# A change to a kernel

A Trainium2 kernel in raw Bass. Each change is traced through the code before it is run; then its result is given, and at the end why.

## The inputs

From the reference program:

~~~python
kernel_name = 'mk_seq_postln_d2_jaxref_r8_d3d2a6'
~~~

The reference program's inputs, by name, type and shape:

~~~text
L0_attn_x: float32 [2, 512, 512]
L0_attn_w_qkv: float32 [512, 768]
L0_attn_w_o: float32 [512, 512]
L0_ffn_bases: int8 [4, 512, 512]
L0_ffn_alphas: float32 [4, 512, 1]
L1_attn_in_proj_w: float32 [18560, 512]
L1_attn_conv_w: float32 [10240, 1, 4]
L1_attn_conv_b: float32 [10240]
L1_attn_dt_bias: float32 [128]
L1_attn_A_log: float32 [128]
L1_attn_D: float32 [128]
L1_attn_norm_w: float32 [8192]
L1_attn_out_w: float32 [512, 8192]
L1_ffn_base_W: float32 [512, 512]
L1_ffn_gate_W: float32 [28, 512]
L1_ffn_lora_A: float32 [28, 8, 512]
L1_ffn_lora_B: float32 [28, 512, 8]
~~~

## The kernel

This version passes the check below. Parts that the changes do not touch are left out, as marked.

~~~python
from contextlib import ExitStack
import numpy as np
import concourse.bass as bass
from concourse import mybir
F32 = mybir.dt.float32
F32R = mybir.dt.float32r
BF16 = mybir.dt.bfloat16
I8 = mybir.dt.int8
U32 = mybir.dt.uint32
ALU = mybir.AluOpType
ACT = mybir.ActivationFunctionType
AX_X = mybir.AxisListType.X
P = 128
SEQS, SEQ, DIM = 2, 512, 512
CHUNKS = SEQS * SEQ // P
CPS = SEQ // P
KT = DIM // P
EPS = 1e-5
HEADS, KV_HEADS, HD = 32, 8, 16
REP = HEADS // KV_HEADS
GROUP_COLS = (REP + 2) * HD
SCALE = HD ** -0.5
MASKED = -1e30
QUANT = 4
SSM_HEADS, HEAD_P, STATE, GROUPS, TAPS = 128, 64, 128, 8, 4
INNER = SSM_HEADS * HEAD_P
UNIT_HEADS = SSM_HEADS // GROUPS // 2
UNIT = UNIT_HEADS * HEAD_P
UT = UNIT // P
GROUP_W = INNER // GROUPS
STEPS = 2 * CHUNKS
SMALL = UT * (TAPS + 1) + UT
EXPERTS, RANK = 28, 8
LORA = EXPERTS * RANK
LORA_SCALE = 16 / RANK
SIDE = EXPERTS + LORA
class Named:
    def __init__(self, nc, ctx):
        self.nc, self.ctx = nc, ctx
    def sb(self, name, shape, dt=F32):
        return self.ctx.enter_context(self.nc.sbuf_tensor(name, shape, dt))
    def ps(self, name, shape, dt=F32):
        return self.ctx.enter_context(self.nc.psum_tensor(name, shape, dt))
    def sem(self, name):
        return self.ctx.enter_context(self.nc.semaphore(name))
def wait(eng, sem, value):
    if not (isinstance(value, int) and value <= 0):
        eng.wait_ge(sem, value)
def over(ap, n):
    p, a = ap.shape
    return ap.unsqueeze(2).to_broadcast([p, a, n])
def attention(nc, d, keep):
# ... lines 53 to 61 stand in the diff
        alphas = n.sb("alphas", [P, QUANT, DIM])
        wtmp = n.sb("wtmp", [P, DIM])
        ident_b = n.sb("ident_b", [P, P], BF16)
        mask_b = n.sb("mask_b", [P, P], BF16)
        prod = n.sb("rope_prod", [P, 4, CPS, REP + 1, HD // 2])
# ... lines 67 to 107 stand in the diff
                for b in range(SEQS):
                    sp.dma_start(xT[:, :, b * SEQ:(b + 1) * SEQ],
                                 d["xT"].rearrange("(k p) t -> p k t", p=P)[:, :, b * SEQ:(b + 1) * SEQ]).then_inc(in_x[b], 16)
                    if b == 0:
                        sp.dma_start(wqkv[:], d["wqkv"].rearrange("(k p) n -> p k n", p=P)).then_inc(in_w, 16)
                sp.dma_start(cos[:], d["cos"]).then_inc(in_tab, 16)
                sp.dma_start(sin[:], d["sin"]).then_inc(in_tab, 16)
                sp.dma_start(bases[:], d["bases"].rearrange("(k p) q o -> p k q o", p=P)).then_inc(in_q, 16)
                sp.dma_start(alphas[:].rearrange("p q o -> p (q o)"),
                             d["alphas"].to_broadcast([P, QUANT * DIM])).then_inc(in_q, 16)
            @block.tensor
            def _(pe):
                pe.wait_ge(in_w, 16)
                width = KV_HEADS * GROUP_COLS
                for c in range(CHUNKS):
                    if c % CPS == 0:
                        pe.wait_ge(in_x[c // CPS], 16)
                    if c >= 2:
# ... lines 126 to 226 stand in the diff
                done = 0
                for k in range(KT):
                    for q in range(QUANT):
                        dst = wq_t[:, k] if q == 0 else wtmp[:]
                        if done:
                            dve.wait_ge(weight, done)
                        dve.tensor_tensor(dst, alphas[:, q], bases[:, k, q], ALU.mult).then_inc(weight, 1)
                        done += 1
                        if q:
# ... lines 236 to 282 stand in the diff
                pool.memset(mask_b[:], 0.0).then_inc(consts, 1)
                pool.memset(one[:], 1.0).then_inc(consts, 1)
                pool.wait_ge(consts, 3)
                pool.affine_select(out=ident[:], in_=ident[:], compare_op=ALU.not_equal, fill=1.0, base=0,
# ... lines 287 to 334 stand in the diff
        attn, ident, wq_t, acc, xT = keep["attn"], keep["ident"], keep["wq_t"], keep["acc"], keep["xT"]
        cumT, dtT, lastB = keep["cumT"], keep["dtT"], keep["lastB"]
        x0 = n.sb("x0", [P, CHUNKS, DIM])
        wo = n.sb("w_o", [P, KT, DIM])
        x1 = n.sb("x1", [P, CHUNKS, DIM])
        aT = n.sb("srcT", [P, 2, KT, P])
        stats = n.sb("ln_stats", [P, 2, nc.vector.BN_STATS_DIM])
        mv = n.sb("ln_mv", [P, 2 * CHUNKS, 2])
        ve = n.sb("ln_ve", [P, 2 * CHUNKS])
        rstd = n.sb("ln_rstd", [P, 2 * CHUNKS])
        neg_half = n.sb("neg_half", [P, 1])
        w_dt = n.sb("w_dt", [P, KT, SSM_HEADS])
        head_small = n.sb("head_small", [P, 4])
        dt = n.sb("dt", [P, SEQS * SEQ])
        dabs = n.sb("dt_abs", [P, SEQS * SEQ])
        cum = n.sb("cum", [P, SEQS * SEQ])
        ones = n.sb("ones", [P, P])
        pT = n.ps("pT2", [P, 2, 512])
        pM = n.ps("pM2", [P, 2, 512])
        pD = n.ps("pD2", [P, 2, 512])
        in_x0, in_wo, in_dt, in_head = n.sem("in_x0"), n.sem("in_wo"), n.sem("in_dt"), n.sem("in_head")
        const2 = n.sem("const2")
        flipped, flip_out, mm_done, sum_done = n.sem("flipped"), n.sem("flip_out"), n.sem("mm_done"), n.sem("sum_done")
        stats_done, var_done, rstd_done, norm_done = n.sem("stats_done"), n.sem("var_done"), n.sem("rstd_done"), n.sem("norm2_done")
        dt_done, soft, scan = n.sem("dt_done"), n.sem("softplus_steps"), n.sem("decay_steps")
        th_done, th_out, to_dram, last_in = n.sem("th_done"), n.sem("th_out"), n.sem("to_dram"), n.sem("last_in")
        def source(stage, c, k):
            if stage == 0:
                b, cc = divmod(c, CPS)
                kv = b * KV_HEADS + 2 * k
                return attn[:, cc, kv:kv + 2, :].rearrange("p h n -> p (h n)")
            return (x1 if stage == 1 else acc)[:, c, k * P:(k + 1) * P]
        with nc.Block() as block:
            @block.sync
            def _(sp):
# ... lines 370 to 382 left out
                sp.dma_start(lastB[:].rearrange("p c h -> p (c h)"),
                             keep["last_dram"].rearrange("a c h -> a (c h)").to_broadcast([P, CHUNKS * SSM_HEADS])
# ... lines 385 to 387 left out
            def _(pe):
                fills = 0
                def flip(stage, c):
                    nonlocal fills
                    if stage:
                        pe.wait_ge(norm_done, (stage - 1) * CHUNKS + c + 1)
                    wait(pe, flip_out, fills - 1)
                    for k in range(KT):
                        last = pe.transpose(pT[:, fills % 2, k * P:(k + 1) * P], source(stage, c, k), ident[:])
                    last.then_inc(flipped, 1)
                    fills += 1
                def product(stage, c):
                    i = stage * CHUNKS + c
                    pe.wait_ge(flip_out, i + 1)
                    wait(pe, sum_done, i - 1)
                    w = wo if stage == 0 else wq_t
                    for k in range(KT):
                        last = pe.matmul(pM[:, i % 2], aT[:, i % 2, k], w[:, k], start=k == 0, stop=k == KT - 1)
                    last.then_inc(mm_done, 1)
# ... lines 407 to 417 left out
                for b in range(SEQS):
                    for k in range(KT):
                        last = pe.matmul(pD[:, b], w_dt[:, k], xT[:, k, b * SEQ:(b + 1) * SEQ],
                                         start=k == 0, stop=k == KT - 1)
                    last.then_inc(dt_done, 1)
                pe.wait_ge(scan, CHUNKS + 1)
                for i in range(2 * CHUNKS):
# ... lines 425 to 429 left out
                    src = (dt if i < CHUNKS else cum)[:, c * P:(c + 1) * P]
                    pe.transpose(pT[:, i % 2, 0:P], src, ident[:]).then_inc(th_done, 1)
            @block.scalar
            def _(act):
                for i in range(3 * CHUNKS):
                    act.wait_ge(flipped, i + 1)
                    src = pT[:, i % 2].rearrange("p (k t) -> p k t", k=KT)
                    if i < 2 * CHUNKS:
                        wait(act, mm_done, i - 1)
                        dst = aT[:, i % 2]
                    else:
                        c = i - 2 * CHUNKS
                        dst = xT[:, :, c * P:(c + 1) * P]
                    act.activation(dst, src, ACT.Copy).then_inc(flip_out, 1)
                act.wait_ge(in_head, 16)
                act.wait_ge(dt_done, SEQS)
                both = pD[:].rearrange("p b t -> p (b t)")
                act.activation(dt[:], both, ACT.Identity, bias=head_small[:, 0:1]).then_inc(soft, 1)
# ... lines 448 to 450 left out
                act.activation(dabs[:], dabs[:], ACT.Exp, scale=-1.0).then_inc(soft, 1)
                act.wait_ge(soft, 3)
                act.activation(dabs[:], dabs[:], ACT.Ln, bias=1.0).then_inc(soft, 1)
                act.activation(head_small[:, 2:3], head_small[:, 1:2], ACT.Exp).then_inc(soft, 1)
                for i in range(2 * CHUNKS):
                    act.wait_ge(th_done, i + 1)
                    act.activation((dtT if i < CHUNKS else cumT)[:, i % CHUNKS], pT[:, i % 2, 0:P],
                                   ACT.Copy).then_inc(th_out, 1)
            @block.vector
            def _(dve):
# ... lines 461 to 463 left out
                def residual(i):
                    stage, c = divmod(i, CHUNKS)
                    dst, res = (x1, x0) if stage == 0 else (acc, x1)
                    dve.wait_ge(mm_done, i + 1)
                    wait(dve, norm_done, i - CHUNKS + 1)
                    dve.tensor_tensor(dst[:, c], pM[:, i % 2], res[:, c], ALU.add).then_inc(sum_done, 1)
                    dve.wait_ge(sum_done, i + 1)
                    dve.bn_stats(stats[:, i % 2], dst[:, c]).then_inc(stats_done, 1)
# ... lines 472 to 474 left out
                    dve.tensor_scalar(ve[:, i:i + 1], mv[:, i, 1:2], EPS, None, ALU.add).then_inc(var_done, 1)
                def norm(i):
                    stage, c = divmod(i, CHUNKS)
                    dst = x1 if stage == 0 else acc
                    dve.wait_ge(rstd_done, i + 1)
                    dve.tensor_scalar(dst[:, c], dst[:, c], mv[:, i, 0:1], rstd[:, i:i + 1],
                                      ALU.subtract, ALU.mult).then_inc(norm_done, 1)
# ... lines 482 to 489 left out
                dve.scalar_tensor_tensor(dt[:], dt[:], 0.0, dabs[:], ALU.max, ALU.add).then_inc(scan, 1)
                dve.wait_ge(scan, 1)
                dve.tensor_scalar(dabs[:], dt[:], head_small[:, 2:3], -1.0, ALU.mult, ALU.mult).then_inc(stats_done, 1)
                dve.wait_ge(stats_done, 4 * CHUNKS + 1)
                dve.wait_ge(const2, 2)
                for c in range(CHUNKS):
                    cols = slice(c * P, (c + 1) * P)
                    dve.tensor_tensor_scan(cum[:, cols], ones[:], dabs[:, cols], 0.0, ALU.mult, ALU.add).then_inc(scan, 1)
# ... lines 498 to 503 left out
class Plan:
# ... lines 505 to 518 left out
    def events(self, g, k, last):
        fill = len(self.first) + self.fills * g + sum(len(e) for e in self.steps[:k])
        conv = len(self.first) + self.convs * g + sum(e[0] != "cb" for ev in self.steps[:k] for e in ev)
        out = []
        for e in self.steps[k]:
            if not (last and k >= CHUNKS + CPS):
                out.append((e, fill, conv))
            fill = fill + 1
            conv = conv + (e[0] != "cb")
        return out
    def emptied(self, g, k, i, sems):
        flat = [(kk, x) for kk, ev in enumerate(self.steps) for x in ev]
        p = sum(len(e) for e in self.steps[:k]) + i - 2
        if p < 0 and isinstance(g, int) and g == 0:
# ... lines 533 to 539 left out
    def parity(self, k, i):
        assert self.fills % 2 == 0
        return (len(self.first) + sum(len(e) for e in self.steps[:k]) + i) % 2
    def conv_parity(self, k, e):
        assert self.convs % 2 == 0
        at = [x for ev in self.steps[:k] for x in ev if x[0] != "cb"]
        return (len(self.first) + len(at) + [x for x in self.steps[k] if x[0] != "cb"].index(e)) % 2
    def ready(self, g, k, event):
        if isinstance(g, int) and g == 0 and k < 0:
            return self.first.index(event) + 1
# ... lines 550 to 552 left out
        flat = [(kk, x) for kk, ev in enumerate(self.steps) for x in ev if x[0] != "cb"]
        return count + flat.index((k, event)) + 1
PLAN = Plan()
def mixer(nc, d, keep):
    with ExitStack() as ctx:
        n = Named(nc, ctx)
        ident, acc, xT, cumT, dtT, lastB = (keep[k] for k in ("ident", "acc", "xT", "cumT", "dtT", "lastB"))
# ... lines 560 to 566 left out
        X = n.sb("x_channels", [P, UT, SEQS * SEQ])
        BC = n.sb("bc_channels", [P, 2, SEQS * SEQ])
# ... lines 569 to 574 left out
        exps = n.sb("group_exps", [P, 3, CHUNKS, 2 * UNIT_HEADS])
# ... lines 576 to 579 left out
        conv = n.sb("conv", [P, 2, SEQ])
# ... lines 581 to 594 left out
        both = n.sb("both_out", [P, DIM])
        p_gate, p_mix = n.ps("p_gate", [P, 512]), n.ps("p_mix", [P, 2, 512])
        p_out, p_intra, p_inter = n.ps("p_out", [P, 512]), n.ps("p_intra", [P, 512]), n.ps("p_inter", [P, 512])
        p_state, p_flip = n.ps("p_state", [P, 512]), n.ps("p_flip", [P, 512])
# ... lines 599 to 605 left out
        arg_done, exp_done, decay_done = n.sem("arg_done"), n.sem("decay_exp_done"), n.sem("decay_done")
# ... lines 607 to 622 left out
        PER_HALF = SEQS * (CPS - 1)
# ... lines 624 to 629 left out
        def flip_index(g, k, back):
            s = step(g, k)
            if back:
                return 2 * s + (1 if isinstance(s, int) and s == GROUPS * STEPS - 1 else 2)
            return 0 if isinstance(s, int) and s == 0 else 2 * s - 1
        def groups(eng, body):
            body(0, True, False)
            with eng.Fori(1, GROUPS - 1) as g:
                body(g, False, False)
            body(GROUPS - 1, False, True)
        def at(ap, g, ahead=0):
            i = g + ahead
            sub = ap[i:i + 1] if isinstance(i, int) else ap[bass.ds(i, 1)]
            return sub if len(sub.shape) == 2 else sub.rearrange("a p n -> (a p) n")
        with nc.Block() as block:
            @block.sync
            def _(sp):
                def gate_out(g, ahead, half):
                    sp.dma_start(wg[:, half].rearrange("p k n -> p (k n)"),
                                 at(d["w_gate"][:, half], g, ahead)).then_inc(in_gate[half], 16)
                    sp.dma_start(wo[:, half].rearrange("p k n -> p (k n)"),
                                 at(d["w_out"][:, half], g, ahead)).then_inc(in_out[half], 16)
                def channels(g, ahead, half):
                    sp.dma_start(wx[:, half].rearrange("p j k n -> p (j k n)"),
                                 at(d["w_x"][:, half], g, ahead)).then_inc(in_x[half], 16)
                    sp.dma_start(small[:, half], at(d["unit_small"][:, half], g, ahead)).then_inc(in_x[half], 16)
                def b_and_c(g, ahead):
                    sp.dma_start(wbc[:].rearrange("p j k n -> p (j k n)"), at(d["w_bc"], g, ahead)).then_inc(in_bc, 16)
                    sp.dma_start(small_bc[:].rearrange("p j n -> p (j n)"), at(d["bc_small"], g, ahead)).then_inc(in_bc, 16)
# ... lines 659 to 665 left out
                sp.dma_start(dB[:], d["skip"].to_broadcast([P, SSM_HEADS])).then_inc(in_skip, 16)
# ... lines 667 to 670 left out
                def group(g, first, last):
                    for k in range(STEPS):
                        half, c = divmod(k, CHUNKS)
                        s = step(g, k)
                        if c == 1:
                            wait(sp, out_done, s - 1)
# ... lines 677 to 691 left out
            def _(pe):
                freed = {"taps": taps, "cb": cb_done}
                def project(event, bank, half):
                    kind, j, b = event
                    w = wx[:, half, j] if kind == "x" else wbc[:, j]
                    for k in range(KT):
                        last = pe.matmul(p_mix[:, bank], w[:, k], xT[:, k, b * SEQ:(b + 1) * SEQ],
                                         start=k == 0, stop=k == KT - 1)
                    last.then_inc(mix_done, 1)
                pe.wait_ge(in_x[0], 32)
                for i, e in enumerate(PLAN.first):
                    if i == len(PLAN.first) - 3:
                        pe.wait_ge(in_bc, 32)
                    wait(pe, taps, (TAPS - 1) * (i - 1))
                    project(e, i % 2, 0)
                def flip_y(g, k):
# ... lines 708 to 710 left out
                    for j in range(UT):
                        last = pe.transpose(p_flip[:, j * P:(j + 1) * P], y[:, k % 2, j * P:(j + 1) * P], ident[:])
                    last.then_inc(flip_done, 1)
                def project_out(g, k):
# ... lines 715 to 718 left out
                    wait(pe, out_free, s)
                    for j in range(UT):
                        last = pe.matmul(p_out[:], yT[:, k % 2, j], wo[:, half, j], start=j == 0, stop=j == UT - 1)
                    last.then_inc(out_done, 1)
                def group(g, first, last):
                    for k in range(STEPS):
# ... lines 725 to 733 left out
                        wait(pe, flip_out, fi)
# ... lines 735 to 737 left out
                        if half == 0:
                            e, fill, _ = events[0]
                            bank = PLAN.parity(k, 0)
# ... lines 741 to 787 left out
            def _(act):
                def taps_of(event, half):
                    kind, j, _ = event
# ... lines 791 to 793 left out
                def last_tap(event, fill, index, bank, par, half):
# ... lines 795 to 797 left out
                    act.activation(conv[:, par], p_mix[:, bank], ACT.Identity, bias=w[:, TAPS:TAPS + 1],
                                   scale=w[:, TAPS - 1:TAPS]).then_inc(tap_first, 1)
                def activate(event, index, par):
                    kind, j, b = event
                    cols = slice(b * SEQ, (b + 1) * SEQ)
                    dst = X[:, j, cols] if kind == "x" else BC[:, j, cols]
# ... lines 804 to 812 left out
                def empty_y(g, k):
# ... lines 814 to 818 left out
                    act.activation(squares[:], y[:, k % 2], ACT.Square,
                                   accum_out=ssq[:, k // CHUNKS, k % CHUNKS:k % CHUNKS + 1]).then_inc(sq_done, 1)
# ... lines 821 to 858 left out
            def _(dve):
                dve.memset(neg_half[:], -0.5).then_inc(const3, 1)
                def run_taps(event, index, bank, par, half):
                    kind, j, _ = event
# ... lines 863 to 901 left out
                def group(g, first, last):
                    wait(dve, decay_done, step(g, 0))
                    wait(dve, xskip_done, step(g, 0))
                    if isinstance(g, int):
                        heads = slice(g * 2 * UNIT_HEADS, (g + 1) * 2 * UNIT_HEADS)
                    else:
                        heads = bass.ds(g * (2 * UNIT_HEADS), 2 * UNIT_HEADS)
# ... lines 909 to 1020 left out
        ident, x3 = keep["ident"], keep["acc"]
# ... lines 1022 to 1029 left out
        xT = n.sb("x3T", [P, 2, KT, P])
        side = n.sb("side", [P, 2, SIDE])
        top = n.sb("top8", [P, 2, 8])
# ... lines 1033 to 1038 left out
        pT = n.ps("pT4", [P, 2, 512])
        pB = n.ps("pB4", [P, 2, 512])
        pS = n.ps("pS4", [P, 2, 512])
# ... lines 1042 to 1109 left out
                def empty(c):
                    act.wait_ge(flipped, c + 1)
                    wait(act, base_done, c - 1)
                    act.activation(xT[:, c % 2], pT[:, c % 2].rearrange("p (k t) -> p k t", k=KT), ACT.Copy).then_inc(flip_out, 1)
                    act.wait_ge(side_done, c + 1)
                    wait(act, h_done, c - 1)
                    act.activation(side[:, c % 2], pS[:, c % 2, 0:SIDE], ACT.Copy).then_inc(side_out, 1)
                    act.wait_ge(pick_steps, PICK * c + 4)
                    act.activation(pick[:, c % 2, 3:4], pick[:, c % 2, 2:3], ACT.Exp).then_inc(gap_exp, 1)
# ... lines 1119 to 1190 left out
            "ident": n.sb("ident", [P, P]),
# ... lines 1192 to 1195 left out
            "xT": n.sb("xT", [P, KT, SEQS * SEQ]),
# ... lines 1197 to 1202 left out
            keep["attn"] = n0.sb("attn", [P, CPS, SEQS * KV_HEADS, REP * HD])
# ... lines 1204 to 1259 left out
~~~

## The check

Each version is built for the chip and then run in the instruction-level simulator with its race detector on. The run must end, and the outputs must be finite and agree with the reference within bounds. A version can fail by a data race, a semaphore race, a deadlock, NaN or inf, wrong values, a read of memory that it has not written, or a refusal by the build. The simulator fills memory that was never written with NaN and refuses most reads of bytes that still belong to an earlier tile.

## Change 1, to the kernel above

~~~diff
--- before.py
+++ after.py
@@ -53,9 +53,12 @@
     with ExitStack() as ctx:
         n = Named(nc, ctx)
         attn, ident, wq_t = keep["attn"], keep["ident"], keep["wq_t"]
+        ITS = SEQS * KV_HEADS
+        ROWS = 4 * HD
+        MAX_AT = 3 * HD
         xT = n.sb("xT0", [P, KT, SEQS * SEQ])
         wqkv = n.sb("wqkv", [P, KT, KV_HEADS * GROUP_COLS])
-        qkv = n.sb("qkv", [P, SEQS * KV_HEADS, CPS, GROUP_COLS])
+        qkv = n.sb("qkv", [P, ITS, CPS, GROUP_COLS])
         cos = n.sb("cos", [P, CPS, HD // 2])
         sin = n.sb("sin", [P, CPS, HD // 2])
         bases = n.sb("bases", [P, KT, QUANT, DIM], I8)
@@ -67,41 +70,67 @@
         one = n.sb("one", [P, 2, HD])
         q_rot = n.sb("q_rot", [P, CPS, REP, HD])
         k_rot = n.sb("k_rot", [P, CPS, HD])
-        qs = n.sb("q_split", [P, 2, CPS, REP, 2, 2, HD], F32R)
-        ks = n.sb("k_split", [P, 2, CPS, 4, 2, HD], F32R)
-        vs = n.sb("v_static", [P, 2, CPS, HD])
-        qT = n.sb("qT", [P, 2, REP // 2, SEQ], F32R)
+        qs = n.sb("q_split", [P, 2, CPS, REP, ROWS], F32R)
+        ks = n.sb("k_split", [P, 2, CPS, 2, ROWS], F32R)
+        vs = n.sb("v_one", [P, 2, CPS, HD + 1])
+        qT = n.sb("qT", [P, REP // 2, SEQ], F32R)
+        qmT = n.sb("qmT", [P, REP // 2, SEQ], F32R)
         kT = n.sb("kT", [P, 2, SEQ], F32R)
-        probs = n.sb("probs", [P, REP, SEQ])
-        probsT = n.sb("probsT", [P, 2, SEQ])
-        top = n.sb("row_max", [P, 2 * CPS, REP])
-        ntop = n.sb("neg_max", [P, 2 * CPS, REP])
-        total = n.sb("row_sum", [P, 2 * CPS, REP])
-        inv = n.sb("inv_sum", [P, 2 * CPS, REP])
-        pS = n.ps("pS", [P, REP, 512])
-        pT = n.ps("pT", [P, 2, 512])
-        pO = n.ps("pO", [P, 2, 512])
+        WIDE = P * CPS * (CPS + 1) // 2
+        probsT = n.sb("probsT", [P, 2, WIDE])
+        top = n.sb("row_max", [P, CPS, REP])
+        inv = n.sb("inv_sum", [P, CPS * REP])
+        pF = n.ps("pF", [P, 4, 512])
+        pK = n.ps("pK", [P, 3, 512])
+        pO = n.ps("pO", [P, 512])
         in_x = [n.sem(f"in_x{b}") for b in range(SEQS)]
         in_w, in_tab, in_q = n.sem("in_w"), n.sem("in_tab"), n.sem("in_q")
         consts, weight = n.sem("consts"), n.sem("weight_steps")
         proj_done, proj_out = n.sem("proj_done"), n.sem("proj_out")
         rope = n.sem("rope_steps")
-        s_done, max_done, nmax_done, exp_done = n.sem("s_done"), n.sem("max_done"), n.sem("nmax_done"), n.sem("exp_done")
-        t_done, t_act, t_dve = n.sem("t_done"), n.sem("t_evac_act"), n.sem("t_evac_dve")
-        pv_done, inv_done, norm_done = n.sem("pv_done"), n.sem("inv_done"), n.sem("norm_done")
-        ROPE = 13
-        FILLS = 3 + CPS * REP
-        PAIR = 2
-        def evac_of(fill):
-            if fill < 3:
-                return "dve", fill + 1
-            unit = fill - 3
-            return ("act", unit // 2 + 1) if unit % 2 == 0 else ("dve", 3 + unit // 2 + 1)
-        def wait_evac(eng, it, fill):
-            if fill < 0:
-                it, fill = it - 1, fill + FILLS
-            who, nth = evac_of(fill)
-            wait(eng, t_act if who == "act" else t_dve, it * (8 if who == "act" else 11) + nth)
+        rows_done = n.sem("rows_done")
+        f_done, f_act, f_dve = n.sem("fill_done"), n.sem("fill_out_act"), n.sem("fill_out_dve")
+        max_high, max_done = n.sem("max_high"), n.sem("max_done")
+        k_done, exp_done, pv_done = n.sem("key_scores"), n.sem("exp_done"), n.sem("pv_done")
+        inv_done, norm_done = n.sem("inv_done"), n.sem("norm_done")
+        ROPE = 14
+        UNITS = [(0, (0, 2, 1, 3)), (1, (0, 2)), (1, (1, 3))] + [(qc, (r,)) for qc in (2, 3) for r in range(REP)]
+        AHEAD = [("q", 0), ("q", 1), ("k", 0)] + [("max", u) for u in range(len(UNITS))]
+        BODY = [("q", 0), ("qm", 0), ("q", 1), ("qm", 1), ("k", 0)] + AHEAD[3:]
+        HEADS_K = REP * 3
+        assert len(BODY) % 4 == 0 and HEADS_K % 3 == 0
+        def bank(what):
+            return (len(AHEAD) + BODY.index(what)) % 4
+        def filled(it, what):
+            if isinstance(it, int) and it < 0:
+                return AHEAD.index(what) + 1
+            if isinstance(it, int) and it == ITS - 1:
+                return len(AHEAD) + len(BODY) * it + what[1] + 1
+            return len(AHEAD) + len(BODY) * it + BODY.index(what) + 1
+        def out_of(it, what):
+            if what[0] == "qm":
+                return f_act, it * 2 + what[1] + 1
+            return f_dve, (it + 1) * len(AHEAD) + AHEAD.index(what) + 1
+        def claimed(it, what):
+            p = BODY.index(what) - 4
+            if p < 0:
+                it, p = it - 1, p + len(BODY)
+                if isinstance(it, int) and it < 0:
+                    return out_of(-1, AHEAD[p - (len(BODY) - len(AHEAD))])
+            return out_of(it, BODY[p])
+        def bodies(eng, body):
+            for par in range(2):
+                body(par, par)
+            with eng.Fori(1, ITS // 2 - 1) as pair:
+                for par in range(2):
+                    body(pair * 2 + par, par)
+            for par in range(2):
+                body(ITS - 2 + par, par)
+        def more(it):
+            return not (isinstance(it, int) and it == ITS - 1)
+        def k_units(r):
+            return [[(0, 0)], [(1, 0), (3, 3 * P)], [(2, 0)]]
+        BLOCK_AT = {0: 0, 1: 512, 3: 512 + 3 * P, 2: 1024}
         with nc.Block() as block:
             @block.sync
             def _(sp):
@@ -126,101 +155,126 @@
                         pe.wait_ge(proj_out, c - 1)
                     for lo, hi in ((0, 512), (512, width)):
                         for k in range(KT):
-                            last = pe.matmul(pS[:, 2 * (c % 2) + lo // 512, 0:hi - lo], xT[:, k, c * P:(c + 1) * P],
+                            last = pe.matmul(pF[:, 2 * (c % 2) + lo // 512, 0:hi - lo], xT[:, k, c * P:(c + 1) * P],
                                              wqkv[:, k, lo:hi], start=k == 0, stop=k == KT - 1)
                     last.then_inc(proj_done, 1)
                 pe.wait_ge(proj_out, CHUNKS)
-                pe.wait_ge(consts, 6)
-                def pair_of_heads(pair):
-                    for par in range(PAIR):
-                        it = pair * PAIR + par
-                        def fill(i):
-                            wait_evac(pe, it, i - 2)
-                            return pT[:, (par * FILLS + i) % 2]
-                        def scores(qc, r):
-                            half = slice(64 * (r % 2), 64 * (r % 2) + 64)
-                            if r == 0 and qc == 0:
-                                wait_evac(pe, it, 2)
-                            if qc:
-                                pe.wait_ge(exp_done, it * CPS * REP + (qc - 1) * REP + r + 1)
-                            pe.matmul(pS[:, r, 0:(qc + 1) * P], qT[half, par, r // 2, qc * P:(qc + 1) * P],
-                                      kT[half, par, 0:(qc + 1) * P], start=True, stop=False)
-                            pe.matmul(pS[:, r, qc * P:(qc + 1) * P], ident_b[:], mask_b[:],
-                                      start=False, stop=True).then_inc(s_done, 1)
-                        def flip_probs(qc, r):
-                            pe.wait_ge(exp_done, it * CPS * REP + qc * REP + r + 1)
-                            bank = fill(3 + qc * REP + r)
-                            for j in range(qc + 1):
-                                last = pe.transpose(bank[:, j * P:(j + 1) * P], probs[:, r, j * P:(j + 1) * P], ident[:])
-                            last.then_inc(t_done, 1)
-                        def values(qc, r):
-                            wait_evac(pe, it, 3 + qc * REP + r)
-                            if r == 0:
-                                wait(pe, norm_done, it * CPS + qc - 1)
-                            for j in range(qc + 1):
-                                last = pe.matmul(pO[:, qc % 2, r * HD:(r + 1) * HD],
-                                                 probsT[:, (qc * REP + r) % 2, j * P:(j + 1) * P],
-                                                 vs[:, par, j, :], start=j == 0, stop=j == qc)
-                            last.then_inc(pv_done, 1)
-                        pe.wait_ge(rope, it * ROPE + ROPE)
-                        for j in range(REP // 2):
-                            bank = fill(j)
-                            for c in range(CPS):
-                                src = qs[:, par, c, 2 * j:2 * j + 2].rearrange("p h s u e -> p (h s u e)")
-                                last = pe.transpose(bank[:, c * P:(c + 1) * P], src.bitcast(F32), ident[:])
-                            last.then_inc(t_done, 1)
-                        bank = fill(2)
-                        for c in range(CPS):
-                            src = ks[:, par, c].rearrange("p u s e -> p (u s e)")
-                            last = pe.transpose(bank[:, c * P:(c + 1) * P], src.bitcast(F32), ident[:])
-                        last.then_inc(t_done, 1)
-                        for r in range(REP):
-                            scores(0, r)
-                        for qc in range(CPS):
-                            for r in range(REP):
-                                flip_probs(qc, r)
-                                if qc + 1 < CPS:
-                                    scores(qc + 1, r)
-                                if r:
-                                    values(qc, r - 1)
-                            values(qc, REP - 1)
-                pair_of_heads(0)
-                with pe.Fori(1, SEQS * KV_HEADS // PAIR) as pair:
-                    pair_of_heads(pair)
+                pe.wait_ge(consts, 10)
+                def flip_q(b, par, j):
+                    for c in range(CPS):
+                        src = qs[:, par, c, 2 * j:2 * j + 2].rearrange("p h n -> p (h n)")
+                        last = pe.transpose(pF[:, b, c * P:(c + 1) * P], src.bitcast(F32), ident[:])
+                    last.then_inc(f_done, 1)
+                def flip_k(b, par):
+                    for c in range(CPS):
+                        src = ks[:, par, c].rearrange("p u n -> p (u n)")
+                        last = pe.transpose(pF[:, b, c * P:(c + 1) * P], src.bitcast(F32), ident[:])
+                    last.then_inc(f_done, 1)
+                def for_maxima(b, par, u, it_next):
+                    qc, heads = UNITS[u]
+                    wide = (qc + 1) * P
+                    for i, r in enumerate(heads):
+                        if i == 2:
+                            pe.wait_ge(rows_done, it_next + 1)
+                        rows = slice(ROWS * (r % 2), ROWS * (r % 2) + ROWS)
+                        pe.matmul(pF[:, b, i * wide:(i + 1) * wide], qT[rows, r // 2, qc * P:(qc + 1) * P],
+                                  kT[rows, par, 0:wide], start=True, stop=False)
+                        last = pe.matmul(pF[:, b, (i + 1) * wide - P:(i + 1) * wide], ident_b[:], mask_b[:],
+                                         start=False, stop=True)
+                        if i == 1 and len(heads) > 2:
+                            last.then_inc(rows_done, 1)
+                    last.then_inc(f_done, 1)
+                def key_scores(it, par, r):
+                    rows = slice(ROWS * (r % 2), ROWS * (r % 2) + ROWS)
+                    if r % 2 == 0:
+                        pe.wait_ge(*out_of(it, ("qm", r // 2)))
+                    for u, unit in enumerate(k_units(r)):
+                        wait(pe, exp_done, it * HEADS_K + r * 3 + u - 2)
+                        for j, at in unit:
+                            wide = (CPS - j) * P
+                            pe.matmul(pK[:, u, at:at + wide], kT[rows, par, j * P:(j + 1) * P],
+                                      qmT[rows, r // 2, j * P:], start=True, stop=False)
+                            last = pe.matmul(pK[:, u, at:at + P], mask_b[:], ident_b[:], start=False, stop=True)
+                        last.then_inc(k_done, 1)
+                def values(it, par, r):
+                    pe.wait_ge(exp_done, it * HEADS_K + r * 3 + 3)
+                    if r == 0:
+                        wait(pe, norm_done, it)
+                    for qc in range(CPS):
+                        dst = pO[:, (qc * REP + r) * (HD + 1):(qc * REP + r + 1) * (HD + 1)]
+                        for j in range(qc + 1):
+                            at = BLOCK_AT[j] + (qc - j) * P
+                            last = pe.matmul(dst, probsT[:, r % 2, at:at + P], vs[:, par, j], start=j == 0, stop=j == qc)
+                    last.then_inc(pv_done, 1)
+                pe.wait_ge(rope, ROPE)
+                for i, (what, j) in enumerate(AHEAD):
+                    if i == 3:
+                        pe.wait_ge(*out_of(-1, ("k", 0)))
+                    elif i > 3:
+                        pe.wait_ge(*out_of(-1, AHEAD[i - 4]))
+                    if what == "q":
+                        flip_q(i % 4, 0, j)
+                    elif what == "k":
+                        flip_k(i % 4, 0)
+                    else:
+                        for_maxima(i % 4, 0, j, 0)
+                def body(it, par):
+                    ahead = more(it)
+                    def claim(what):
+                        pe.wait_ge(*claimed(it, what))
+                        return bank(what)
+                    def maxima(lo, hi):
+                        for u in range(lo, hi):
+                            for_maxima(claim(("max", u)), 1 - par, u, it + 1)
+                    if ahead:
+                        pe.wait_ge(rope, (it + 2) * ROPE)
+                        flip_q(claim(("q", 0)), 1 - par, 0)
+                    pe.wait_ge(max_done, it + 1)
+                    flip_q(claim(("qm", 0)), par, 0)
+                    if ahead:
+                        flip_q(claim(("q", 1)), 1 - par, 1)
+                    flip_q(claim(("qm", 1)), par, 1)
+                    key_scores(it, par, 0)
+                    if ahead:
+                        flip_k(claim(("k", 0)), 1 - par)
+                    key_scores(it, par, 1)
+                    values(it, par, 0)
+                    if ahead:
+                        pe.wait_ge(*out_of(it, ("k", 0)))
+                        maxima(0, 4)
+                    key_scores(it, par, 2)
+                    values(it, par, 1)
+                    if ahead:
+                        maxima(4, 8)
+                    key_scores(it, par, 3)
+                    values(it, par, 2)
+                    if ahead:
+                        maxima(8, len(UNITS))
+                    values(it, par, 3)
+                bodies(pe, body)
             @block.scalar
             def _(act):
                 for c in range(CHUNKS):
                     act.wait_ge(proj_done, c + 1)
-                    src = pS[:, 2 * (c % 2):2 * (c % 2) + 2].rearrange("p a n -> p (a n)")[:, 0:KV_HEADS * GROUP_COLS]
+                    src = pF[:, 2 * (c % 2):2 * (c % 2) + 2].rearrange("p a n -> p (a n)")[:, 0:KV_HEADS * GROUP_COLS]
                     act.activation(qkv[:, c // CPS * KV_HEADS:(c // CPS + 1) * KV_HEADS, c % CPS],
                                    src.rearrange("p (g n) -> p g n", g=KV_HEADS), ACT.Copy).then_inc(proj_out, 1)
-                def pair_of_heads(pair):
-                    for par in range(PAIR):
-                        it = pair * PAIR + par
-                        def exps(qc, r):
-                            act.wait_ge(nmax_done, it * CPS + qc + 1)
-                            wait(act, t_done, it * FILLS + 3 + (qc - 1) * REP + r + 1 if qc
-                                 else (it - 1) * FILLS + 3 + (CPS - 1) * REP + r + 1)
-                            act.activation(probs[:, r, 0:(qc + 1) * P], pS[:, r, 0:(qc + 1) * P], ACT.Exp,
-                                           bias=ntop[:, par * CPS + qc, r:r + 1], scale=SCALE,
-                                           accum_out=total[:, par * CPS + qc, r:r + 1]).then_inc(exp_done, 1)
-                        def empty(qc, r):
-                            if r % 2:
-                                return
-                            f = 3 + qc * REP + r
-                            act.wait_ge(t_done, it * FILLS + f + 1)
-                            wait(act, pv_done, it * CPS * REP + qc * REP + r - 1)
-                            act.activation(probsT[:, (qc * REP + r) % 2, 0:(qc + 1) * P],
-                                           pT[:, (par * FILLS + f) % 2, 0:(qc + 1) * P], ACT.Copy).then_inc(t_act, 1)
-                        for qc in range(CPS):
-                            for r in range(REP):
-                                exps(qc, r)
-                                if r:
-                                    empty(qc, r - 1)
-                            empty(qc, REP - 1)
-                pair_of_heads(0)
-                with act.Fori(1, SEQS * KV_HEADS // PAIR) as pair:
-                    pair_of_heads(pair)
+                def body(it, par):
+                    def rows_of_maxima(j):
+                        act.wait_ge(f_done, filled(it, ("qm", j)))
+                        act.activation(qmT[:, j], pF[:, bank(("qm", j))], ACT.Copy).then_inc(f_act, 1)
+                    def exps(r):
+                        wait(act, pv_done, it * REP + r - 1)
+                        for u, unit in enumerate(k_units(r)):
+                            act.wait_ge(k_done, it * HEADS_K + r * 3 + u + 1)
+                            wide = 2 * P if u == 2 else 4 * P
+                            act.activation(probsT[:, r % 2, u * 512:u * 512 + wide], pK[:, u, 0:wide], ACT.Exp,
+                                           scale=SCALE).then_inc(exp_done, 1)
+                    rows_of_maxima(0)
+                    rows_of_maxima(1)
+                    for r in range(REP):
+                        exps(r)
+                bodies(act, body)
             @block.vector
             def _(dve):
                 dve.wait_ge(in_q, 32)
@@ -236,47 +290,57 @@
                             dve.wait_ge(weight, done)
                             dve.tensor_tensor(wq_t[:, k], wq_t[:, k], wtmp[:], ALU.add).then_inc(weight, 1)
                             done += 1
-                def pair_of_heads(pair):
-                    for par in range(PAIR):
-                        it = pair * PAIR + par
-                        for i in range(3):
-                            dve.wait_ge(t_done, it * FILLS + i + 1)
-                            dst = qT[:, par, i] if i < 2 else kT[:, par]
-                            dve.tensor_copy(dst, pT[:, (par * FILLS + i) % 2].bitcast(F32)).then_inc(t_dve, 1)
-                        def empty(qc, r):
-                            if r % 2 == 0:
-                                return
-                            f = 3 + qc * REP + r
-                            dve.wait_ge(t_done, it * FILLS + f + 1)
-                            wait(dve, pv_done, it * CPS * REP + qc * REP + r - 1)
-                            dve.tensor_copy(probsT[:, (qc * REP + r) % 2, 0:(qc + 1) * P],
-                                            pT[:, (par * FILLS + f) % 2, 0:(qc + 1) * P]).then_inc(t_dve, 1)
-                        def maxima(qc):
-                            at = par * CPS + qc
-                            dve.wait_ge(s_done, it * CPS * REP + (qc + 1) * REP)
-                            dve.tensor_reduce(top[:, at], pS[:, :, 0:(qc + 1) * P], AX_X, ALU.max).then_inc(max_done, 1)
-                            dve.wait_ge(max_done, it * CPS + qc + 1)
-                            dve.tensor_scalar(ntop[:, at], top[:, at], -SCALE, None, ALU.mult).then_inc(nmax_done, 1)
-                        def normalise(qc):
-                            at = par * CPS + qc
-                            dve.wait_ge(exp_done, it * CPS * REP + (qc + 1) * REP)
-                            dve.reciprocal(inv[:, at], total[:, at]).then_inc(inv_done, 1)
-                            dve.wait_ge(inv_done, it * CPS + qc + 1)
-                            dve.wait_ge(pv_done, it * CPS * REP + (qc + 1) * REP)
-                            out = attn[:, qc, bass.ds(it, 1), :].rearrange("p a n -> p (a n)")
-                            dve.tensor_tensor(out.rearrange("p (r e) -> p r e", r=REP),
-                                              pO[:, qc % 2, 0:REP * HD].rearrange("p (r e) -> p r e", r=REP),
-                                              over(inv[:, at], HD), ALU.mult).then_inc(norm_done, 1)
-                        maxima(0)
-                        for qc in range(CPS):
-                            for r in range(REP):
-                                empty(qc, r)
-                            if qc + 1 < CPS:
-                                maxima(qc + 1)
-                            normalise(qc)
-                pair_of_heads(0)
-                with dve.Fori(1, SEQS * KV_HEADS // PAIR) as pair:
-                    pair_of_heads(pair)
+                def read_fill(it, what, b, par):
+                    dve.wait_ge(f_done, filled(it, what))
+                    kind, i = what
+                    if kind == "max":
+                        qc, heads = UNITS[i]
+                        src = pF[:, b, 0:len(heads) * (qc + 1) * P].rearrange("p (h t) -> p h t", h=len(heads))
+                        if len(heads) == REP:
+                            dst = top[:, qc].rearrange("p (a b) -> p b a", b=2)
+                            src = src.rearrange("p (b a) t -> p b a t", b=2)
+                        else:
+                            dst = top[:, qc, heads[0]:heads[-1] + 1:2]
+                        dve.tensor_reduce(dst, src, AX_X, ALU.max).then_inc(f_dve, 1)
+                    else:
+                        dve.tensor_copy(qT[:, i] if kind == "q" else kT[:, par], pF[:, b]).then_inc(f_dve, 1)
+                def rows(it, par):
+                    dve.wait_ge(*out_of(it, AHEAD[-1]))
+                    high, low = qs[:, par, :, :, MAX_AT], qs[:, par, :, :, MAX_AT + 1]
+                    dve.tensor_scalar(high, top[:], -1.0, None, ALU.mult).then_inc(max_high, 1)
+                    dve.wait_ge(max_high, it + 2)
+                    dve.scalar_tensor_tensor(low, top[:], -1.0, high.bitcast(F32), ALU.mult, ALU.subtract).then_inc(max_done, 1)
+                def normalise(it):
+                    dve.wait_ge(pv_done, (it + 1) * REP)
+                    o = pO[:, 0:CPS * REP * (HD + 1)].rearrange("p (a e) -> p a e", e=HD + 1)
+                    dve.reciprocal(inv[:], o[:, :, HD]).then_inc(inv_done, 1)
+                    dve.wait_ge(inv_done, it + 1)
+                    if isinstance(it, int):
+                        dst = attn[:, :, it, :]
+                    else:
+                        dst = attn[:, :, bass.ds(it, 1), :].rearrange("p c a n -> p c (a n)")
+                    dve.tensor_tensor(dst.rearrange("p c (r e) -> p c r e", r=REP),
+                                      o[:, :, 0:HD].rearrange("p (c r) e -> p c r e", r=REP),
+                                      inv[:].rearrange("p (c r) -> p c r", r=REP).unsqueeze(3).to_broadcast([P, CPS, REP, HD]),
+                                      ALU.mult).then_inc(norm_done, 1)
+                for i, what in enumerate(AHEAD):
+                    read_fill(-1, what, i % 4, 0)
+                rows(-1, 0)
+                def body(it, par):
+                    def take(what):
+                        read_fill(it, what, bank(what), 1 - par)
+                    if more(it):
+                        take(("q", 0))
+                        take(("q", 1))
+                    if not (isinstance(it, int) and it == 0):
+                        normalise(it - 1)
+                    if more(it):
+                        take(("k", 0))
+                        for u in range(len(UNITS)):
+                            take(("max", u))
+                        rows(it, 1 - par)
+                bodies(dve, body)
+                normalise(ITS - 1)
             @block.gpsimd
             def _(pool):
                 pool.memset(ident[:], 0.0).then_inc(consts, 1)
@@ -287,48 +351,55 @@
                                    pattern=[[-1, P]], channel_multiplier=1).then_inc(consts, 1)
                 pool.affine_select(out=mask_b[:], in_=mask_b[:], compare_op=ALU.is_ge, fill=MASKED, base=0,
                                    pattern=[[-1, P]], channel_multiplier=1).then_inc(consts, 1)
-                pool.wait_ge(consts, 5)
+                pool.memset(qs[:].rearrange("p a c h n -> p (a c h n)").bitcast(F32), 0.0).then_inc(consts, 1)
+                pool.memset(ks[:].rearrange("p a c u n -> p (a c u) n")[:, :, MAX_AT:].bitcast(F32), 0.0).then_inc(consts, 1)
+                pool.memset(vs[:].rearrange("p a c n -> p (a c) n")[:, :, HD:], 1.0).then_inc(consts, 1)
+                pool.wait_ge(consts, 8)
+                pool.memset(ks[:].rearrange("p a c u n -> p (a c u) n")[:, :, MAX_AT:MAX_AT + 2].bitcast(F32), 1.0).then_inc(consts, 1)
                 pool.tensor_copy(ident_b[:], ident[:]).then_inc(consts, 1)
-                def rotate(pair):
-                    for par in range(PAIR):
-                        it = pair * PAIR + par
+                def rotate(it, par):
+                    if isinstance(it, int):
+                        src = qkv[:, it]
+                    else:
                         src = qkv[:, bass.ds(it, 1)].rearrange("p a c n -> p (a c) n")
-                        heads = src[:, :, 0:(REP + 1) * HD].rearrange("p c (h i two) -> p c h i two", h=REP + 1, two=2)
-                        even, odd = heads[:, :, :, :, 0], heads[:, :, :, :, 1]
-                        shape = [P, CPS, REP + 1, HD // 2]
-                        co = cos[:].unsqueeze(2).to_broadcast(shape)
-                        si = sin[:].unsqueeze(2).to_broadcast(shape)
-                        base = it * ROPE
-                        wait(pool, rope, base)
-                        for n_, (a, t) in enumerate(((even, co), (odd, si), (even, si), (odd, co))):
-                            pool.tensor_tensor(prod[:, n_], a, t, ALU.mult).then_inc(rope, 1)
-                        pool.wait_ge(rope, base + 4)
-                        for at, (a, b, op) in enumerate(((0, 1, ALU.subtract), (2, 3, ALU.add))):
-                            q_out = q_rot[:].rearrange("p c h (i two) -> p c h i two", two=2)[:, :, :, :, at]
-                            k_out = k_rot[:].rearrange("p c (i two) -> p c i two", two=2)[:, :, :, at]
-                            pool.tensor_tensor(q_out, prod[:, a, :, 0:REP], prod[:, b, :, 0:REP], op).then_inc(rope, 1)
-                            pool.tensor_tensor(k_out, prod[:, a, :, REP], prod[:, b, :, REP], op).then_inc(rope, 1)
-                        pool.wait_ge(rope, base + 8)
-                        wait(pool, t_done, (it - 2) * FILLS + 3)
-                        wait(pool, pv_done, (it - 1) * CPS * REP)
-                        q_in = q_rot[:].rearrange("p c h e -> p (c h) e").unsqueeze(2).to_broadcast([P, CPS * REP, 2, HD])
-                        k_in = k_rot[:].unsqueeze(2).to_broadcast([P, CPS, 4, HD])
-                        q_parts = qs[:, par].rearrange("p c h s u e -> p (c h) s u e")
-                        q_high, q_low = q_parts[:, :, 0], q_parts[:, :, 1]
-                        k_high, k_low = ks[:, par, :, :, 0], ks[:, par, :, :, 1]
-                        pool.tensor_tensor(q_high, q_in, one[:].unsqueeze(1).to_broadcast([P, CPS * REP, 2, HD]),
-                                           ALU.mult).then_inc(rope, 1)
-                        pool.tensor_tensor(k_high, k_in, one[:, 0:1].unsqueeze(1).to_broadcast([P, CPS, 4, HD]),
-                                           ALU.mult).then_inc(rope, 1)
-                        pool.wait_ge(rope, base + 10)
-                        pool.tensor_tensor(q_low, q_in, q_high.bitcast(F32), ALU.subtract).then_inc(rope, 1)
-                        pool.tensor_tensor(k_low, k_in, k_high.bitcast(F32), ALU.subtract).then_inc(rope, 1)
-                        pool.tensor_copy(vs[:, par], src[:, :, (REP + 1) * HD:]).then_inc(rope, 1)
+                    heads = src[:, :, 0:(REP + 1) * HD].rearrange("p c (h i two) -> p c h i two", h=REP + 1, two=2)
+                    even, odd = heads[:, :, :, :, 0], heads[:, :, :, :, 1]
+                    shape = [P, CPS, REP + 1, HD // 2]
+                    co = cos[:].unsqueeze(2).to_broadcast(shape)
+                    si = sin[:].unsqueeze(2).to_broadcast(shape)
+                    base = it * ROPE
+                    wait(pool, rope, base)
+                    for n_, (a, t) in enumerate(((even, co), (odd, si), (even, si), (odd, co))):
+                        pool.tensor_tensor(prod[:, n_], a, t, ALU.mult).then_inc(rope, 1)
+                    pool.wait_ge(rope, base + 4)
+                    for at, (a, b, op) in enumerate(((0, 1, ALU.subtract), (2, 3, ALU.add))):
+                        q_out = q_rot[:].rearrange("p c h (i two) -> p c h i two", two=2)[:, :, :, :, at]
+                        k_out = k_rot[:].rearrange("p c (i two) -> p c i two", two=2)[:, :, :, at]
+                        pool.tensor_tensor(q_out, prod[:, a, :, 0:REP], prod[:, b, :, 0:REP], op).then_inc(rope, 1)
+                        pool.tensor_tensor(k_out, prod[:, a, :, REP], prod[:, b, :, REP], op).then_inc(rope, 1)
+                    pool.wait_ge(rope, base + 8)
+                    if not (isinstance(it, int) and it < 2):
+                        pool.wait_ge(f_done, filled(it - 2, ("qm", 1)))
+                        pool.wait_ge(pv_done, (it - 1) * REP)
+                    q_in = q_rot[:].rearrange("p c h e -> p (c h) e")
+                    q_parts = qs[:, par].rearrange("p c h n -> p (c h) n")
+                    k_parts = ks[:, par].rearrange("p c u n -> p c (u n)").rearrange("p c (a e) -> p c a e", e=HD)
+                    q_high, q_low = q_parts[:, :, 0:2 * HD].rearrange("p a (u e) -> p a u e", u=2), q_parts[:, :, 2 * HD:3 * HD]
+                    k_high, k_low = k_parts[:, :, 0:8:2], k_parts[:, :, 1:8:4]
+                    pool.tensor_tensor(q_high, q_in.unsqueeze(2).to_broadcast([P, CPS * REP, 2, HD]),
+                                       one[:].unsqueeze(1).to_broadcast([P, CPS * REP, 2, HD]), ALU.mult).then_inc(rope, 1)
+                    pool.tensor_tensor(k_high, k_rot[:].unsqueeze(2).to_broadcast([P, CPS, 4, HD]),
+                                       one[:, 0:1].unsqueeze(1).to_broadcast([P, CPS, 4, HD]), ALU.mult).then_inc(rope, 1)
+                    pool.memset(qs[:, par, :, :, MAX_AT:MAX_AT + 2].rearrange("p c h n -> p (c h) n").bitcast(F32),
+                                0.0).then_inc(rope, 1)
+                    pool.wait_ge(rope, base + 11)
+                    pool.tensor_tensor(q_low, q_in, q_high[:, :, 0].bitcast(F32), ALU.subtract).then_inc(rope, 1)
+                    pool.tensor_tensor(k_low, k_rot[:].unsqueeze(2).to_broadcast([P, CPS, 2, HD]),
+                                       k_high[:, :, 0:4:2].bitcast(F32), ALU.subtract).then_inc(rope, 1)
+                    pool.tensor_copy(vs[:, par, :, 0:HD], src[:, :, (REP + 1) * HD:]).then_inc(rope, 1)
                 pool.wait_ge(in_tab, 32)
                 pool.wait_ge(proj_out, CHUNKS)
-                rotate(0)
-                with pool.Fori(1, SEQS * KV_HEADS // PAIR) as pair:
-                    rotate(pair)
+                bodies(pool, rotate)
 def layer0_tail(nc, d, keep):
     with ExitStack() as ctx:
         n = Named(nc, ctx)
~~~

### Trace

1. Hunks in order.
- Hunk 1: `ITS`=16, `ROWS`=64, `MAX_AT`=48.
- Hunk 2: new shapes for `qs`, `ks`, `vs` (17 columns); `qT` single-buffered; new `qmT`; `probsT` 2×1280; PSUM `pF` 4, `pK` 3, `pO` 1 banks; new semaphores and count helpers; `ROPE`=14.
- Hunk 3, PE: projection into `pF`; `consts` 10; prologue and body. ACT: `qmT` copies, exps from `pK`.
- Hunk 4, DVE: `read_fill`, `rows`, `normalise`.
- Hunk 5, Pool: four memsets; `rotate` rewritten.

2. Space. PSUM is 4+3+1 = 8 banks, the full count. In SBUF, `qs` (8 KiB), `ks` (4 KiB) and `qT`+`qmT` (8 KiB) match the old sizes, and `probsT` at 10 KiB replaces 8+4 KiB.

3. `consts`. Three memsets give 3, two selects 5, three new memsets 8. After `pool.wait_ge(consts, 8)` the 1.0 memset over the zeroed `ks` columns gives 9 and the `ident_b` copy 10, which PE awaits. The same wait orders the `qs` zeroing before any `rotate`.

4. Who writes each byte that is transposed? `qs`: columns 0:32 high, 32:48 low, 48:64 memset. `ks` in blocks of 16: `0:8:2` writes 0,2,4,6, `1:8:4` writes 1,5, and the memset covers 3,7. The contraction is qh·kh + qh·kl + ql·kh, plus columns 48,49 times 1. `vs` column 16 holds 1.0. `rope` counts 4+4+3+3 = 14, with waits at 4, 8, 11, each a complete batch, so the order of the Pool cores does not matter.

5. Fill counts. `UNITS` has 11 entries, `AHEAD` 14, `BODY` 16; both asserts hold. PE's body issues q0, qm0, q1, qm1, k0, max0..10, which is `BODY` order, so `filled` = 14+16·it+index+1. Trip 15 fills only qm0 and qm1: 255, 256. DVE takes q0, q1, k0, maxima, which is `AHEAD` order, matching `out_of`. `bodies` runs 0, 1, then pairs 1..6 (2..13), then 14, 15.

6. Is a `pF` bank refilled while being read?
- Trip 0, q0: bank 14%4 = 2; `claimed` gives p = 12, `AHEAD[10]`, bank 2, `f_dve` ≥ 11.
- Trip 5, max0 (index 5): bank 3; claims qm0 (bank 15%4 = 3), `f_act` ≥ 11, ACT's eleventh copy.
- Trip 15, qm0: bank 3 claims max8 of trip 14 (27%4 = 3); qm1: bank 1 claims max10 (29%4 = 1).
- Prologue: `proj_out` ≥ 8 frees all banks; i=3 waits `f_dve` ≥ 3, covering `qT` and `kT`; later fills wait for fill i−4.
Each fill has one reader engine, so ACT and DVE never share a fill.

7. Row tiles in one bank. The Trainium skill, PSUM, states that different row tiles may not write one bank at once. Unit 0 puts heads 0,2 (rows 0:64) and 1,3 (rows 64:128) in one bank. The increment of `rows_done` sits on the last matmul of i=1, and i=2 waits `it_next + 1`: 1 in the prologue, 2 in trip 0, 16 in trip 14, one increment per pass. Units 1 and 2 keep to one parity. The mask matmuls span all 128 rows and so share rows with both neighbours. `pK` banks change row half only across the `exp_done` wait.

8. Several `start=True` groups per bank. The same page says such a matmul clears the bank's bits but not its data. Each score group ends with its mask matmul before the next starts, and each `pO` group runs j = 0..qc unbroken, so no open sum loses its bits. `pO` uses 16×17 = 272 columns. `matmul(..., mask_b, ident_b)` yields the transposed mask, which suits key-by-query scores.

9. `probsT` layout. Block 0 at 0:512, block 1 (384 wide) at 512, block 3 at 896, block 2 (256 wide) at 1024, ending at 1280 = `WIDE`. The exps read 512, 512, 256 columns, all written by that head's matmuls. For qc=3, `values` reads 384, 768, 1152, 896: the last query chunk of each block.

10. Reuse of the small buffers. The Trainium skill, TensorE, states that matmuls complete in program order.
- `pK`: fill n waits `exp_done` ≥ n−2, the exp of fill n−3.
- `probsT`: head m waits `pv_done` ≥ m−1, the values of head m−2.
- `pO`: `wait(pe, norm_done, it)`, met by `normalise(it - 1)`; through `pv_done` this also orders the next write of `inv`.
- `qT`, `kT[1-par]`, `qmT`: their readers lie in PE's previous body, before the flip whose `f_done` the writer awaits.
- `top`: `rows(it-1)` brings `max_done` to it+1; PE waits for that before qm0, and DVE's `take(("q", 1))` follows, so the new reduces come after the last read. `rows` waits on its own `f_dve` count and on `max_high` ≥ it+2 (1 for trip −1).

11. `qs` has two writers. Does `rotate(it)` overrun? It waits `filled(it-2, qm1)` (18 for it=2), the last PE read of that parity, which itself follows DVE's `rows` through `max_done`. `pv_done` ≥ (it−1)·4 frees `vs`; `ks` was flipped a body earlier. Conversely, `rows(it, 1-par)` follows `rotate(it+1)` through `pe.wait_ge(rope, (it + 2) * ROPE)` and the later fills. The in-loop memset re-zeroes columns 48,49 so the maxima are of plain scores.

12. Cycles. `rotate(it+1)` needs only PE's body it−1. `values(it, 0)` needs `normalise(it-1)`, which follows q0 and q1, both filled earlier. DVE's k0 is the last DVE read that `maxima(0, 4)` awaits, and `flip_k` is issued before that wait. `key_scores(2)` needs the exps of head 1, which wait on `pv_done` from the previous trip's head 3. Trip 14 waits `rope` 224 = 16·14, the final count. Every wait has an earlier producer.

13. Values and operands. Unit 0's view maps source order (b,a) to head 2a+b: 0,2,1,3, as filled. The exp argument is SCALE·(s−max) ≈ ≤ 0; masked entries give 0; the diagonal keeps each row sum positive, so the reciprocal is finite. `o` index qc·4+r matches `(c r)`. Pool touches no PSUM; each DVE instruction has at most one PSUM input. New forms are an ACT write of float32r into `qmT` and a float32 matmul of 17 columns at 68-byte steps, which is element-aligned; on odd widths the Trainium skill does not say.

14. Weighing. No printed line shows an unordered access, an unmet count or an unwritten read. The riskiest new access is unit 0's switch of row half inside one `pF` bank, closed by `pe.wait_ge(rows_done, it_next + 1)`; next is the shared `qs`, closed by `pool.wait_ge(f_done, filled(it - 2, ("qm", 1)))`. What remains is a possible build refusal of the new forms in step 13. The version is expected to pass.

Verdict before the run: it passes the check (chance of passing: 74 in 100).

### Result

The version passed the check.

## Why change 1 passed

A near version failed with a data race:

~~~text
PsumBankConflict: PSUM bank conflict (core 0): PE WRITE(pF) and the earlier PE WRITE(pF) both use PSUM bank 3, partitions 0-31, and nothing orders them: the earlier instruction is PE instruction #77 and engine PE is only synchronized with PE instructions through #76. PSUM collision: two Tensor Engine matmuls from different row tiles (stationary operands at SBUF partitions 0 and 64, tiling mode 64x128) write the same PSUM bank quadrant (partitions 0-127 and 0-127) without ordering. The PE array runs different row tiles of one tiling mode concurrently; on trn2 this is NRT error 1004 (PSUM_COLLISION) at 4 or more fp32 columns per matmul and silently wrong sums at 1-2 columns.
[cut]
~~~

From that version to this one:

~~~diff
--- before.py
+++ after.py
@@ -89,4 +89,5 @@
         proj_done, proj_out = n.sem("proj_done"), n.sem("proj_out")
         rope = n.sem("rope_steps")
+        rows_done = n.sem("rows_done")
         f_done, f_act, f_dve = n.sem("fill_done"), n.sem("fill_out_act"), n.sem("fill_out_dve")
         max_high, max_done = n.sem("max_high"), n.sem("max_done")
@@ -94,5 +95,5 @@
         inv_done, norm_done = n.sem("inv_done"), n.sem("norm_done")
         ROPE = 14
-        UNITS = [(qc, tuple(range(r, r + n_))) for qc, n_ in ((0, 4), (1, 2), (2, 1), (3, 1)) for r in range(0, REP, n_)]
+        UNITS = [(0, (0, 2, 1, 3)), (1, (0, 2)), (1, (1, 3))] + [(qc, (r,)) for qc in (2, 3) for r in range(REP)]
         AHEAD = [("q", 0), ("q", 1), ("k", 0)] + [("max", u) for u in range(len(UNITS))]
         BODY = [("q", 0), ("qm", 0), ("q", 1), ("qm", 1), ("k", 0)] + AHEAD[3:]
@@ -170,8 +171,10 @@
                         last = pe.transpose(pF[:, b, c * P:(c + 1) * P], src.bitcast(F32), ident[:])
                     last.then_inc(f_done, 1)
-                def for_maxima(b, par, u):
+                def for_maxima(b, par, u, it_next):
                     qc, heads = UNITS[u]
                     wide = (qc + 1) * P
                     for i, r in enumerate(heads):
+                        if i == 2:
+                            pe.wait_ge(rows_done, it_next + 1)
                         rows = slice(ROWS * (r % 2), ROWS * (r % 2) + ROWS)
                         pe.matmul(pF[:, b, i * wide:(i + 1) * wide], qT[rows, r // 2, qc * P:(qc + 1) * P],
@@ -179,4 +182,6 @@
                         last = pe.matmul(pF[:, b, (i + 1) * wide - P:(i + 1) * wide], ident_b[:], mask_b[:],
                                          start=False, stop=True)
+                        if i == 1 and len(heads) > 2:
+                            last.then_inc(rows_done, 1)
                     last.then_inc(f_done, 1)
                 def key_scores(it, par, r):
@@ -213,5 +218,5 @@
                         flip_k(i % 4, 0)
                     else:
-                        for_maxima(i % 4, 0, j)
+                        for_maxima(i % 4, 0, j, 0)
                 def body(it, par):
                     ahead = more(it)
@@ -221,5 +226,5 @@
                     def maxima(lo, hi):
                         for u in range(lo, hi):
-                            for_maxima(claim(("max", u)), 1 - par, u)
+                            for_maxima(claim(("max", u)), 1 - par, u, it + 1)
                     if ahead:
                         pe.wait_ge(rope, (it + 2) * ROPE)
@@ -292,5 +297,10 @@
                         qc, heads = UNITS[i]
                         src = pF[:, b, 0:len(heads) * (qc + 1) * P].rearrange("p (h t) -> p h t", h=len(heads))
-                        dve.tensor_reduce(top[:, qc, heads[0]:heads[-1] + 1], src, AX_X, ALU.max).then_inc(f_dve, 1)
+                        if len(heads) == REP:
+                            dst = top[:, qc].rearrange("p (a b) -> p b a", b=2)
+                            src = src.rearrange("p (b a) t -> p b a t", b=2)
+                        else:
+                            dst = top[:, qc, heads[0]:heads[-1] + 1:2]
+                        dve.tensor_reduce(dst, src, AX_X, ALU.max).then_inc(f_dve, 1)
                     else:
                         dve.tensor_copy(qT[:, i] if kind == "q" else kT[:, par], pF[:, b]).then_inc(f_dve, 1)
~~~

The most fragile place is `for_maxima`, where several heads share one `pF` bank while `rows = slice(ROWS * (r % 2), ...)` puts even heads on partitions 0:64 and odd heads on 64:128. The rule comes from the Trainium skill, PSUM: different row tiles may not write one bank at once, and software must order them. The message states the same rule.

In the near version the first unit was heads (0,1,2,3). In the prologue it is fill i=3, bank 3, the bank the message names, with stationary operands at partitions 0 and 64. The 64 projection matmuls and 12 transposes make #76, so #77 is the score matmul of head 0, and head 1's is the first to follow it from partition 64; the race detector did not count the full-height mask matmul between them as ordering them.

This version regroups `UNITS` to `(0, 2, 1, 3)`, `(0, 2)`, `(1, 3)`, leaving one change of half per pass. There `last.then_inc(rows_done, 1)` on the mask matmul of i=1 and `pe.wait_ge(rows_done, it_next + 1)` before i=2 order it: values 1 to 16, one increment per pass. By the Trainium skill, TensorE, matmuls complete in program order, so that increment covers head 0 too. The `top` view in `read_fill` maps the new order back to heads. Each `pK` bank changes half only behind an `exp_done` wait. A chip run is not run.

The trace in hindsight. Step 7 decided it, naming the `rows_done` pair, with counts 1, 2, 16 that recount correctly. Step 7's remark that the mask matmuls share rows with both neighbours carries no ordering for the race detector: the near version had them too and was reported. Step 2's SBUF comparison is partial. The pass settles step 13's doubts for the build and simulator only: the float32r write into `qmT` and the 17-column matmul were accepted; on the chip, not run.

To carry over. When a change packs several matmul outputs into one PSUM bank, list the start partition and the tiling mode of each stationary operand; wherever matmuls of one tiling mode move to another row tile within the same bank quadrant, look for what orders them, such as a PE wait before the later one whose increment covers the earlier matmul, or an explicit drain.
